# A change to a kernel

A Trainium2 kernel in raw Bass. Each change is traced through the code before it is run; then its result is given, and at the end why.

## The inputs

From the reference program:

~~~python
kernel_name = 'mk_gnn_preln_d1_gnn_r32_f8d3ec'
~~~

The reference program's inputs, by name, type and shape:

~~~text
x: float32 [50000, 128]
src: int32 [25000]
dst: int32 [25000]
L0_gnn_W1_0: float32 [256, 128]
L0_gnn_b1_0: float32 [128]
L0_gnn_W2_0: float32 [128, 128]
L0_gnn_b2_0: float32 [128]
L0_gnn_ln_g0: float32 [128]
L0_gnn_ln_b0: float32 [128]
L0_gnn_W1_1: float32 [256, 128]
L0_gnn_b1_1: float32 [128]
L0_gnn_W2_1: float32 [128, 128]
L0_gnn_b2_1: float32 [128]
L0_gnn_ln_g1: float32 [128]
L0_gnn_ln_b1: float32 [128]
~~~

## The kernel

This version passes the check below. Parts that the changes do not touch are left out, as marked.

~~~python
from contextlib import ExitStack
import concourse.bass as bass
from concourse import mybir
F32 = mybir.dt.float32
I32 = mybir.dt.int32
ALU = mybir.AluOpType
ACT = mybir.ActivationFunctionType
AX = mybir.AxisListType
P = 128
EPS = 1e-5
SLOPE = 0.01
RING = 4
W = 112
PE_ADDS = 2
LAG = 8
FIRST = -3
EARLY = LAG - 3
class Group:
    def __init__(self, i, c):
        self.i, self.c = i, c
        self.static = isinstance(i, int)
        self.slot, self.half = c % RING, c % 2
        self.active = not self.static or 0 <= c < Group.COUNT
        self.last = self.static and c == Group.COUNT - 1
    def __add__(self, k):
        return Group(self.i, self.c + k)
    def __sub__(self, k):
        return Group(self.i, self.c - k)
    @property
    def n(self):
        return self.c if self.static else self.i * RING + self.c
    @property
    def before(self):
        return min(self.n, Group.COUNT) if self.static else self.n
    @property
    def q(self):
        return self.c // RING if self.static else self.i + self.c // RING
    @property
    def n2(self):
        return self.c // 2 if self.static else self.i * 2 + self.c // 2
def build(nc, x, src, dst, weights, out):
    N, D = x.shape
    E = src.shape[0]
    NODE_TILES = -(-N // P)
    ROW = 2 * P
    PAIRS = -(-E // ROW)
    EDGE_TILES = 2 * PAIRS
    NPAD = -(-N // (4 * P)) * 4 * P
    SUM_TILES = NPAD // P + 1
    GROUPS = NPAD // (4 * P)
    assert GROUPS == PAIRS and GROUPS % 2 == 0
    Group.COUNT = GROUPS
    LAST_STEP = GROUPS + LAG + 5
    LOOP_FROM = LAG + 8
    LOOPS = (GROUPS - 3 - LOOP_FROM) // RING
    LAST_LOADS = N // P - (GROUPS - 1) * 4 + 1
    COLS = 16
    LINES = NODE_TILES // COLS + 1
    STARTS = LINES * COLS
    PB, CB = P.bit_length() - 1, COLS.bit_length() - 1
    AHEAD = 448
    PAD = 98304.0
    LAST = N - P
    h_dram = [nc.dram_tensor(f"h{l}_rows", [NPAD, D], F32, kind="Internal").ap() for l in range(2)]
    sums_dram = nc.dram_tensor("sums_rows", [SUM_TILES * P, D], F32, kind="Internal").ap()
    b_dram = nc.dram_tensor("b_rows", [(PAIRS + 1) * ROW, D + 1], F32, kind="Internal").ap()
    starts_dram = nc.dram_tensor("starts", [STARTS], I32, kind="Internal").ap()
    with ExitStack() as ctx:
        def sb(name, shape, dt=F32):
            return ctx.enter_context(nc.sbuf_tensor(name, shape, dt))
        def sem(name):
            return ctx.enter_context(nc.semaphore(name))
        ident = sb("ident", [P, P])
        ones_row = sb("ones_row", [1, P])
        eps_col = sb("eps_col", [P, 1])
# ... lines 76 to 86 left out
        psum = [ctx.enter_context(nc.psum_tensor(f"psum{i}", [P, 4, P], F32)) for i in range(8)]
        blanks_made = sem("blanks_made")
        masks_made = sem("masks_made")
        consts_set = sem("consts_set")
# ... lines 91 to 150 left out
        CONSTS = 13
        FLAG = 4
        row_mean = sb("row_mean", [P, 2])
        biases = sb("biases", [P, 2, 2, D])
        PARTS = 3
        KINDS = 4 * PARTS
# ... lines 157 to 170 left out
        MASKS = 11
        NODE_V = [5, 7, 8]
        EDGE_V, EDGE_T = 13, 6
# ... lines 174 to 181 left out
        w_win = sb("w_win", [P, RING, 4, D + 1])
        w_xf = sb("w_xf", [P, RING, 4, D])
        w_hj = sb("w_hj", [P, 2, 2, D])
        w_h = sb("w_h", [P, RING, 4, D])
        w_hjT = sb("w_hjT", [P, 2, P])
        w_b = sb("w_b", [P, 2, 2, D + 1])
        w_rel = sb("w_rel", [P, 4])
        w_oh = sb("w_oh", [P, RING, 4, P])
        w_ohT = sb("w_ohT", [P, 2, 4, W])
        w_xiT = sb("w_xiT", [P, 4 * W])
        w_z = sb("w_z", [P, 2, 4, D])
        w_hid = sb("w_hid", [P, 2, 4, D])
        w_agT = sb("w_agT", [P, 4 * P])
        w_sq = sb("w_sq", [P, 4, D])
        w_ssq = sb("w_ssq", [P, 2, 4])
        w_scaled = sb("w_scaled", [P, 2, 4, D])
        w_fin = sb("w_fin", [P, 2, 4, D])
        w_pos = sb("w_pos", [P, 2, 4, D])
        w_out = sb("w_out", [P, RING, 4, D])
        w_stats = sb("w_stats", [P, 6, 6])
        w_mean = sb("w_mean", [P, 6, 2])
        w_var = sb("w_var", [P, 10])
        w_root = sb("w_root", [P, 10])
        w_inv = sb("w_inv", [P, 10])
        w_shift = sb("w_shift", [P, 6])
        p_ohT = psum[0][:, :, :].rearrange("p a b -> p (a b)").bitcast(BF16).rearrange("p (a b) -> p a b", a=4)
        p_y, p_h = (psum[4], psum[7]), psum[2]
        oh_b = w_oh[:, :, :, :].rearrange("p s j n -> p (s j n)").bitcast(BF16).rearrange("p (s j n h) -> p s j n h", s=RING, j=4, h=2)
        p_xiT = psum[1][:, :, :].rearrange("p a b -> p (a b)")[:, 0:4 * W]
        p_agT = psum[3][:, :, :].rearrange("p a b -> p (a b)")
        p_hjT, p_b, p_counts = psum[5][:, 0:2, :], psum[6][:, 0:2, :], psum[5][0:KINDS, 2, :]
        def per_layer(name):
            return [sem(f"{name}{l}") for l in range(2)]
        xj_in = [[sem(f"xj_in{l}_{k}") for k in range(RING)] for l in range(2)]
        x_in = [[sem(f"x_in{l}_{k}") for k in range(RING)] for l in range(2)]
        win_in = [[sem(f"win_in{l}_{k}") for k in range(RING)] for l in range(2)]
        xf_in = [sem(f"xf_in{k}") for k in range(RING)]
        b_out = [[sem(f"b_out{l}_{k}") for k in range(2)] for l in range(2)]
        stored = [[sem(f"stored{l}_{k}") for k in range(RING)] for l in range(2)]
        index_made = per_layer("index_made")
        stats_made, means_made, var_made = per_layer("stats_made"), per_layer("means_made"), per_layer("var_made")
        rooted, inv_made, shift_made = per_layer("rooted"), per_layer("inv_made"), per_layer("shift_made")
        hj_made, h_made = per_layer("hj_made"), per_layer("h_made")
        rel_made, oh_made = per_layer("rel_made"), per_layer("oh_made")
        oh_turned, ohT_copied = per_layer("oh_turned"), per_layer("ohT_copied")
        x_selected, xiT_copied = per_layer("x_selected"), per_layer("xiT_copied")
        h_summed, hid_made = per_layer("h_summed"), per_layer("hid_made")
        slope_made, windows_added = sem("slope_made"), per_layer("windows_added")
        aggregated, agT_copied, y_summed = per_layer("aggregated"), per_layer("agT_copied"), per_layer("y_summed")
        squared, scaled = per_layer("squared"), per_layer("scaled")
        biased, sloped, leaked = per_layer("biased"), sem("sloped"), per_layer("leaked")
        hj_turned, hjT_copied = per_layer("hj_turned"), per_layer("hjT_copied")
        b_summed, b_made = per_layer("b_summed"), per_layer("b_made")
        edges_counted, counts_copied = sem("edges_counted"), sem("counts_copied")
        def in_slot(slot):
            return (GROUPS - slot + RING - 1) // RING
        def root_active(l, s):
            return not s.static or (-1 if l == 0 else LAG + 3) <= s.n <= GROUPS + LAG + 2
        def root_count(l, s):
            return s.n + 1 - (-1 if l == 0 else LAG + 3)
        def wait_apart(eng, semaphore, value):
            eng.wait_ge(semaphore, value)
            eng.sem_inc(waited, 1)
        def sp_general(sp):
            def node_step(k, base, n):
                table = x if k == 0 else sums_dram
                sp.dma_start(g_rows[:, 0, :], table[bass.ds(base, P), :]).then_inc(node_in[k], 16)
                if k == 2:
                    sp.dma_start(g_x[:, :], x[bass.ds(base, P), :]).then_inc(node_in[k], 16)
                wait_apart(sp, node_vector[k], NODE_V[k] * n + NODE_V[k])
                target = (h_dram[0], h_dram[1], out)[k]
                sp.dma_start(target[bass.ds(base, P), :], g_node[:, 4, :]).then_inc(node_out[k], 16)
                wait_apart(sp, node_out[k], 16 * n + 16)
            sp.wait_ge(setup_done, 3)
            sp.wait_ge(early_done, 4)
            for half in range(2):
                sp.wait_ge(b_out[0][half], 16 * len(range(half, EARLY - 1, 2)))
            for k in range(3):
                if k:
                    sp.dma_start(sums_dram.rearrange("(t p) d -> p t d", p=P),
                                 g_zero[:, :].unsqueeze(1).to_broadcast([P, SUM_TILES, D])).then_inc(sums_zeroed, 16)
                    sp.wait_ge(edge_out[k - 1], 16 * EDGE_TILES)
# ... lines 264 to 266 left out
        def pool_general(pool):
# ... lines 268 to 270 left out
            for l in range(2):
                pool.wait_ge(node_out[l], 16 * NODE_TILES)
                pool.wait_ge(sums_zeroed, 16 * (l + 1))
                with pool.Fori(0, EDGE_TILES) as t:
                    wait_apart(pool, edge_vector[l], EDGE_V * t + 7)
                    for c, table in enumerate((h_dram[l][0:N, :], h_dram[l][0:N, :], sums_dram)):
                        pool.indirect_dma_start(g_rows[:, c, :], None, table,
                                                bass.IndirectOffsetOnAxis(g_idx[:, c:c + 1], 0)).then_inc(edge_in[l], 16)
                    wait_apart(pool, edge_vector[l], EDGE_V * t + EDGE_V)
                    pool.indirect_dma_start(sums_dram, bass.IndirectOffsetOnAxis(g_idx[:, 2:3], 0),
                                            g_msg[:, 1, :], None).then_inc(edge_out[l], 16)
                    wait_apart(pool, edge_out[l], 16 * t + 16)
        def scalar_general(act):
            act.wait_ge(early_done, 4)
            for k in range(3):
                with act.Fori(0, NODE_TILES) as n:
                    act.wait_ge(node_vector[k], NODE_V[k] * n + 2)
                    nc.scalar.activation(g_root[:, 0:1], g_mean[:, 1:2], ACT.Sqrt,
                                         bias=eps_col[:, 0:1]).then_inc(node_root[k], 1)
        def vector_general(dve):
            dve.wait_ge(early_done, 4)
            def node_steps(k, n, steps):
                def step(ins):
                    steps[0] += 1
                    ins.then_inc(node_vector[k], 1)
                    wait_apart(dve, node_vector[k], NODE_V[k] * n + steps[0])
                dve.wait_ge(node_in[k], (16 if k < 2 else 32) * n + (16 if k < 2 else 32))
                step(nc.vector.bn_stats(g_stats[:, :], g_rows[:, 0, :]))
                step(nc.vector.bn_aggr(g_mean[:, :], g_stats[:, :]))
                dve.wait_ge(node_root[k], n + 1)
                step(nc.vector.reciprocal(g_root[:, 1:2], g_root[:, 0:1]))
                if k == 0:
                    step(nc.vector.tensor_scalar(g_node[:, 0, :], g_rows[:, 0, :], g_mean[:, 0:1], 0.0,
                                                 ALU.subtract, ALU.max))
                    step(nc.vector.tensor_scalar(g_node[:, 4, :], g_node[:, 0, :], g_root[:, 1:2], None, ALU.mult))
                    return
                step(nc.vector.tensor_scalar(g_node[:, 0, :], g_rows[:, 0, :], g_mean[:, 0:1], g_root[:, 1:2],
                                             ALU.subtract, ALU.mult))
                step(nc.vector.tensor_tensor(g_node[:, 1, :], g_node[:, 0, :], vecs[:, k - 1, 2, :], ALU.mult))
                step(nc.vector.tensor_tensor(g_node[:, 2, :], g_node[:, 1, :], vecs[:, k - 1, 3, :], ALU.add))
                last = g_node[:, 4, :] if k == 1 else g_node[:, 3, :]
                step(nc.vector.scalar_tensor_tensor(last, g_node[:, 2, :], SLOPE, g_node[:, 2, :], ALU.mult, ALU.max))
                if k == 2:
                    step(nc.vector.tensor_tensor(g_node[:, 4, :], g_node[:, 3, :], g_x[:, :], ALU.add))
            def edge_steps(l, t):
                count = [0]
                def step(ins):
                    count[0] += 1
                    ins.then_inc(edge_vector[l], 1)
                    wait_apart(dve, edge_vector[l], EDGE_V * t + count[0])
# ... lines 321 to 352 left out
        def tensor_general(pe):
            pe.wait_ge(early_done, 4)
            for l in range(2):
                with pe.Fori(0, EDGE_TILES) as t:
                    def after(dve_steps):
                        pe.wait_ge(edge_vector[l], EDGE_V * t + dve_steps)
# ... lines 359 to 374 left out
                    nc.tensor.matmul(psum[5][:, 0, :], g_same[:, 0, :], g_msg[:, 0, :], start=True,
                                     stop=True).then_inc(edge_tensor[l], 1)
        def need(eng, semaphore, count):
            if not isinstance(count, int) or count > 0:
                eng.wait_ge(semaphore, count)
        def need_apart(eng, semaphore, count):
            if not isinstance(count, int):
                wait_apart(eng, semaphore, count)
            elif count > 0:
                eng.wait_ge(semaphore, count)
        def run_steps(eng, step, first):
            for s in range(first, LOOP_FROM):
                step(Group(0, s))
            with eng.Fori(0, LOOPS) as i:
                for u in range(RING):
                    step(Group(i, LOOP_FROM + u))
            for s in range(LOOP_FROM + RING * LOOPS, LAST_STEP + 1):
                step(Group(0, s))
        def load_nodes(eng, table, to, g, signal):
            if table is x and g.last:
                whole = (N - g.n * 4 * P) // P
                for j in range(whole):
                    eng.dma_start(to[:, g.slot, j, :], x[g.n * 4 * P + j * P:g.n * 4 * P + (j + 1) * P, :]).then_inc(signal[g.slot], 16)
                eng.dma_start(to[0:N % P, g.slot, whole, :], x[N - N % P:N, :]).then_inc(signal[g.slot], 16)
            else:
                eng.dma_start(to[:, g.slot, :, :],
                              table[bass.ds(g.n * (4 * P), 4 * P), :].rearrange("(j p) d -> p j d", p=P)).then_inc(signal[g.slot], 16)
        def store_nodes(eng, l, o):
            if l == 1 and o.last:
                whole = (N - o.n * 4 * P) // P
                eng.dma_start(out[o.n * 4 * P:o.n * 4 * P + whole * P, :].rearrange("(j p) d -> p j d", p=P),
                              w_out[:, o.slot, 0:whole, :]).then_inc(stored[l][o.slot], 16)
                eng.dma_start(out[N - N % P:N, :], w_out[0:N % P, o.slot, whole, :]).then_inc(stored[l][o.slot], 16)
            else:
                eng.dma_start((h_dram[1], out)[l][bass.ds(o.n * (4 * P), 4 * P), :].rearrange("(j p) d -> p j d", p=P),
                              w_out[:, o.slot, :, :]).then_inc(stored[l][o.slot], 16)
        def store_pair(eng, l, e):
            need_apart(eng, b_made[l], e.n + 1)
            eng.dma_start(b_dram[bass.ds(e.n * ROW, ROW), :].rearrange("(k p) d -> p k d", p=P),
                          w_b[:, e.half, :, :]).then_inc(b_out[l][e.half], 16)
        def sp_steps(sp, l):
            nodes = x if l == 0 else h_dram[1]
            starts = [sp.alloc_register(f"start{l}_{j}") for j in range(4)]
            def step(s):
                a = s - LAG
                g = a + 3
                if g.active:
                    need_apart(sp, h_made[l] if l == 0 else x_selected[l], g.n - 3)
                    load_nodes(sp, nodes, w_x, g, x_in[l])
                w = a + 3
                if w.active:
                    sp.load(starts, start_row[0:1, bass.ds(w.n * 4, 4)])
                    need_apart(sp, windows_added[l], w.n - 3)
                    p = w + 2 if not w.static or w.n + 2 < PAIRS else Group(0, PAIRS - 1)
                    need_apart(sp, b_out[l][0], (p.n2 + 1) * 16)
                    need_apart(sp, b_out[l][1], ((p + 1).n2) * 16)
                    for j in range(4):
                        at = sp.snap(starts[j], min_val=0, max_val=E)
                        sp.dma_start(w_win[0:W, w.slot, j, :], b_dram[bass.ds(at, W), :]).then_inc(win_in[l][w.slot], 16)
                e, o = s - 1, a - 6
                if l == 0 and e.active:
                    store_pair(sp, l, e)
                if o.active:
                    need_apart(sp, leaked[l], o.n + 1)
                    store_nodes(sp, l, o)
            return step
        def all_stored(sp, l):
            for slot in range(RING):
                sp.wait_ge(stored[l][slot], 16 * in_slot(slot) + (16 if l == 1 and slot == (GROUPS - 1) % RING else 0))
            for half in range(2):
                sp.wait_ge(b_out[l][half], 16 * (PAIRS // 2))
        def pool_steps(pool, l):
            table = x if l == 0 else h_dram[1][0:N, :]
            b_all = vecs[:, l, 3, :].unsqueeze(1).to_broadcast([P, 4, D])
            def step(s):
                e, e1, a = s + 3, s + 1, s - LAG
                f = a - 3
                if l == 0 and e1.active:
                    need_apart(pool, shift_made[l], root_count(l, s))
                    need_apart(pool, hj_turned[l], e1.n - 1)
                    for k in range(2):
                        last = pool.tensor_scalar(w_hj[:, e1.half, k, :], w_xj[:, e1.slot, k, :], w_inv[:, k:k + 1],
                                                  w_shift[:, k:k + 1], ALU.mult, ALU.add)
                    last.then_inc(hj_made[l], 1)
                if f.active:
                    need_apart(pool, leaked[l] if l == 0 else sloped, f.n - 1)
                    need_apart(pool, scaled[l], f.n + 1)
                    pool.tensor_tensor(w_fin[:, f.half, :, :], w_scaled[:, f.half, :, :], b_all, ALU.add).then_inc(biased[l], 1)
                if e.active:
                    if not e.static or e.n >= RING:
                        need_apart(pool, xj_in[l][e.slot], e.q * 32)
                    pool.tensor_copy(w_idx[:, e.slot, :], src_cols[:, bass.ds(e.n * 2, 2)]).then_inc(index_made[l], 1)
                    need_apart(pool, hj_made[l] if l == 0 else hj_turned[l], e.n - 3)
                    need_apart(pool, index_made[l], e.n + 1)
                    for k in range(2):
                        pool.indirect_dma_start(w_xj[:, e.slot, k, :], None, table,
                                                bass.IndirectOffsetOnAxis(w_idx[:, e.slot, k:k + 1], 0)).then_inc(xj_in[l][e.slot], 16)
            return step
        def scalar_steps(act, l):
            selected = ACT.Relu if l == 0 else ACT.Copy
            def normalise(n, first):
                for j in range(first, first + 2):
                    last = nc.scalar.activation(w_h[:, n.slot, j, :], w_x[:, n.slot, j, :], ACT.Identity,
                                                bias=w_shift[:, 2 + j:3 + j], scale=w_inv[:, 2 + j:3 + j])
                return last
            def take_roots(s):
                if root_active(l, s):
                    act.wait_ge(var_made[l], root_count(l, s))
                    cols = slice(0, 10) if l == 0 else slice(6, 10)
                    nc.scalar.activation(w_root[:, cols], w_var[:, cols], ACT.Sqrt).then_inc(rooted[l], 1)
            def step(s):
                e, a = s, s - LAG
                t, n, g, q, eb = a + 1, a + 2, a - 1, a - 2, s - 1
                if a.active:
                    act.wait_ge(x_selected[l], a.n + 1)
                    need(act, h_summed[l], a.n)
                    nc.scalar.activation(w_xiT[:, :], p_xiT[:, :], selected).then_inc(xiT_copied[l], 1)
                if eb.active:
                    if not eb.static or eb.n >= 2:
                        act.wait_ge(b_out[l][eb.half], eb.n2 * 16)
                    nc.scalar.activation(w_b[:, eb.half, :, D], dst_cols[:, bass.ds(eb.n * 2, 2)], ACT.Copy)
                    act.wait_ge(b_summed[l], eb.n + 1)
                    nc.scalar.activation(w_b[:, eb.half, :, 0:D], p_b, ACT.Copy).then_inc(b_made[l], 1)
                if l == 0 and t.active:
                    normalise(t, 2).then_inc(h_made[l], 1)
                take_roots(s)
                if g.active:
                    act.wait_ge(aggregated[l], g.n + 1)
                    need(act, y_summed[l], g.n)
                    nc.scalar.activation(w_agT[:, :], p_agT[:, :], ACT.Copy).then_inc(agT_copied[l], 1)
                if l == 0 and t.active:
                    act.wait_ge(edges_counted, t.n + 1)
                    if e.active:
                        act.wait_ge(hj_turned[l], e.n + 1)
                    nc.scalar.activation(edge_counts[:, bass.ds(t.n * P, P)], p_counts, ACT.Copy).then_inc(counts_copied, 1)
                if e.active:
                    act.wait_ge(hj_turned[l], e.n + 1)
                    need(act, b_summed[l], e.n)
                    nc.scalar.activation(w_hjT[:, :, :], p_hjT, selected).then_inc(hjT_copied[l], 1)
                if l == 0 and a.active:
                    act.wait_ge(h_summed[l], a.n + 1)
                    need(act, hid_made[l], a.n - 1)
                    nc.scalar.activation(w_z[0:W, a.half, 0:PE_ADDS, :], p_h[0:W, 0:PE_ADDS, :], ACT.Copy,
                                         scale=SLOPE).then_inc(slope_made, 1)
                if l == 0 and n.active:
                    act.wait_ge(shift_made[l], root_count(l, s))
                    need(act, x_selected[l], n.n - 3)
                    normalise(n, 0)
                if t.active:
                    act.wait_ge(oh_turned[l], t.n + 1)
                    need(act, x_selected[l], t.n - 1)
                    nc.scalar.activation(w_ohT[:, t.half, :, :], p_ohT[:, :, 0:W], ACT.Copy).then_inc(ohT_copied[l], 1)
                if q.active:
                    act.wait_ge(y_summed[l], q.n + 1)
                    for j in range(4):
                        last = nc.scalar.activation(w_sq[:, j, :], p_y[q.half][:, j, :], ACT.Square,
                                                    accum_out=w_ssq[:, q.half, j:j + 1])
                    last.then_inc(squared[l], 1)
                if l == 1:
                    v = a - 3
                    if eb.active:
                        store_pair(act, l, eb)
                    if v.active:
                        need_apart(act, leaked[l], v.n - 3)
                        load_nodes(act, x, w_xf, v, xf_in)
            return step
        def vector_steps(dve, l):
            g_all = vecs[:, l, 2, :]
            def leaky(o):
                if o.active:
                    dve.wait_ge(biased[l], o.n + 1)
                    if l == 0:
                        if not o.static or o.n >= RING:
                            dve.wait_ge(stored[l][o.slot], o.q * 16)
                        to, signal = w_out[:, o.slot, :, :], leaked[l]
                    else:
                        need(dve, leaked[l], o.n - 1)
                        to, signal = w_pos[:, o.half, :, :], sloped
                    nc.vector.scalar_tensor_tensor(to, w_fin[:, o.half, :, :], SLOPE, w_fin[:, o.half, :, :], ALU.mult,
                                                   ALU.max).then_inc(signal, 1)
            def step(s):
                e, a = s, s - LAG
                e1, a2, f, o = s + 1, a + 2, a - 3, a - 4
                norm_pair, norm_nodes = l == 0 and e1.active, l == 0 and a2.active
                if norm_pair:
                    dve.wait_ge(xj_in[l][e1.slot], (e1.q + 1) * 32)
                    for k in range(2):
                        last = nc.vector.bn_stats(w_stats[:, k, :], w_xj[:, e1.slot, k, :])
                if norm_nodes:
                    dve.wait_ge(x_in[l][a2.slot], (a2.q + 1) * 16 + (LAST_LOADS * 16 - 16 if a2.last else 0))
                    for j in range(4):
                        last = nc.vector.bn_stats(w_stats[:, 2 + j, :], w_x[:, a2.slot, j, :])
                if norm_pair or norm_nodes:
                    last.then_inc(stats_made[l], 1)
                if a2.active:
                    dve.wait_ge(win_in[l][a2.slot], (a2.q + 1) * 64)
                    need(dve, oh_made[l], a2.n)
                    nc.vector.tensor_scalar(w_rel[0:W, :], w_win[0:W, a2.slot, :, D], group_neg[0:W, bass.ds(a2.n, 1)], None,
                                            ALU.add).then_inc(rel_made[l], 1)
                if norm_pair or norm_nodes:
                    need_apart(dve, stats_made[l], root_count(l, s))
                if norm_pair or norm_nodes:
                    lo, hi = (0 if norm_pair else 2), (6 if norm_nodes else 2)
                    for k in range(lo, hi):
                        last = nc.vector.bn_aggr(w_mean[:, k, :], w_stats[:, k, :])
                    last.then_inc(means_made[l], 1)
                if f.active:
                    dve.wait_ge(squared[l], f.n + 1)
                    last_var = nc.vector.tensor_scalar(w_var[:, 6:10], w_ssq[:, f.half, :], 1.0 / D, EPS, ALU.mult, ALU.add)
                if a2.active:
                    need(dve, y_summed[l], a2.n - 3)
                    dve.wait_ge(rel_made[l], a2.n + 1)
                    nc.vector.tensor_tensor(w_oh[0:W, a2.slot, :, :], node_iota[0:W, :, :],
                                            w_rel[0:W, :].unsqueeze(2).to_broadcast([W, 4, P]), ALU.is_equal).then_inc(oh_made[l], 1)
                if norm_pair or norm_nodes:
                    dve.wait_ge(means_made[l], root_count(l, s))
                    last_var = nc.vector.tensor_scalar(w_var[:, lo:hi], w_mean[:, lo:hi, 1], EPS, None, ALU.add)
                if root_active(l, s):
                    last_var.then_inc(var_made[l], 1)
                leaky(o)
                if root_active(l, s):
                    dve.wait_ge(rooted[l], root_count(l, s))
                    if l == 0:
                        need(dve, hj_made[l], e1.before)
                        need(dve, h_made[l], a2.before)
                    cols = slice(0, 10) if l == 0 else slice(6, 10)
                    nc.vector.reciprocal(w_inv[:, cols], w_root[:, cols]).then_inc(inv_made[l], 1)
                    dve.wait_ge(inv_made[l], root_count(l, s))
                if norm_pair or norm_nodes:
                    nc.vector.scalar_tensor_tensor(w_shift[:, :], w_mean[:, :, 0], -1.0, w_inv[:, 0:6], ALU.mult,
                                                   ALU.mult).then_inc(shift_made[l], 1)
                if f.active:
                    need(dve, biased[l], f.n - 1)
                    for j in range(4):
                        last = nc.vector.scalar_tensor_tensor(w_scaled[:, f.half, j, :], p_y[f.half][:, j, :], w_inv[:, 6 + j:7 + j],
                                                              g_all, ALU.mult, ALU.mult)
                    last.then_inc(scaled[l], 1)
                added = PE_ADDS if l == 0 else 0
                if a.active:
                    dve.wait_ge(h_summed[l], a.n + 1)
                    if added:
                        dve.wait_ge(slope_made, a.n + 1)
                    need(dve, hid_made[l], a.n - 1)
                    nc.vector.tensor_tensor(w_z[0:W, a.half, added:4, :], p_h[0:W, added:4, :], w_win[0:W, a.slot, added:4, 0:D],
                                            ALU.add).then_inc(windows_added[l], 1)
                if l == 1 and o.active:
                    dve.wait_ge(sloped, o.n + 1)
                    if not o.static or o.n >= RING:
                        dve.wait_ge(stored[l][o.slot], o.q * 16)
                    dve.wait_ge(xf_in[o.slot], (o.q + 1) * 16 + (LAST_LOADS * 16 - 16 if o.last else 0))
                    nc.vector.tensor_tensor(w_out[:, o.slot, :, :], w_pos[:, o.half, :, :], w_xf[:, o.slot, :, :],
                                            ALU.add).then_inc(leaked[l], 1)
                if a.active:
                    need(dve, aggregated[l], a.n - 1)
                    if added:
                        nc.vector.tensor_tensor(w_hid[0:W, a.half, 0:added, :], p_h[0:W, 0:added, :], w_z[0:W, a.half, 0:added, :],
                                                ALU.max)
                    dve.wait_ge(windows_added[l], a.n + 1)
                    nc.vector.scalar_tensor_tensor(w_hid[0:W, a.half, added:4, :], w_z[0:W, a.half, added:4, :], SLOPE,
                                                   w_z[0:W, a.half, added:4, :], ALU.mult, ALU.max).then_inc(hid_made[l], 1)
            return step
        def tensor_steps(pe, l):
            w1b = w1[l][:, 1, :]
            def step(s):
                e, a = s, s - LAG
                t, g = a + 1, a - 1
                if a.active:
                    pe.wait_ge(ohT_copied[l], a.n + 1)
                    need(pe, xiT_copied[l], a.n)
                    if l == 0:
                        pe.wait_ge(h_made[l], a.n + 1)
                    else:
                        pe.wait_ge(x_in[l][a.slot], (a.q + 1) * 16)
                    for j in range(4):
                        rows = w_h[:, a.slot, j, :] if l == 0 else w_x[:, a.slot, j, :]
                        last = nc.tensor.matmul(p_xiT[:, j * W:(j + 1) * W], rows, w_ohT[:, a.half, j, :], start=True, stop=True)
                    last.then_inc(x_selected[l], 1)
                if g.active:
                    pe.wait_ge(hid_made[l], g.n + 1)
                    need(pe, agT_copied[l], g.n)
                    for j in range(4):
                        last = nc.tensor.matmul(p_agT[:, j * P:(j + 1) * P], w_hid[0:W, g.half, j, :], w_oh[0:W, g.slot, j, :],
                                                start=True, stop=True)
                    last.then_inc(aggregated[l], 1)
                if l == 0 and t.active:
                    need(pe, counts_copied, t.n)
                    need(pe, hjT_copied[l], e.before)
                    for j in range(4):
                        last = nc.tensor.matmul(p_counts, tile_ones[:, j, :], oh_b[0:W, t.slot, j, :, 1], start=(j == 0), stop=(j == 3))
                    last.then_inc(edges_counted, 1)
                if e.active:
                    if l == 0:
                        need(pe, counts_copied, t.n)
                        pe.wait_ge(hj_made[l], e.n + 1)
                    else:
                        pe.wait_ge(xj_in[l][e.slot], (e.q + 1) * 32)
                    need(pe, hjT_copied[l], e.n)
                    for k in range(2):
                        rows = w_hj[:, e.half, k, :] if l == 0 else w_xj[:, e.slot, k, :]
                        last = nc.tensor.transpose(p_hjT[:, k, :], rows, ident[:, :])
                    last.then_inc(hj_turned[l], 1)
                if a.active:
                    pe.wait_ge(xiT_copied[l], a.n + 1)
                    need(pe, hid_made[l], a.n)
                    for j in range(4):
                        with_window = l == 0 and j < PE_ADDS
                        last = nc.tensor.matmul(p_h[0:W, j, :], w_xiT[:, j * W:(j + 1) * W], w1d[l][:, :], start=True,
                                                stop=not with_window)
                        if with_window:
                            last = nc.tensor.matmul(p_h[0:W, j, :], ident[0:W, 0:W], w_win[0:W, a.slot, j, 0:D], start=False, stop=True)
                    last.then_inc(h_summed[l], 1)
                if e.active:
                    need(pe, b_made[l], e.n)
                    if e.static:
                        pe.wait_ge(biases_made, l + 1)
# ... lines 690 to 695 left out
                if t.active:
                    pe.wait_ge(oh_made[l], t.n + 1)
                    need(pe, ohT_copied[l], t.n)
                    for j in range(4):
                        last = nc.tensor.transpose(p_ohT[:, j, 0:W], oh_b[0:W, t.slot, j, :, 1], ident_b[0:W, 0:W])
                    last.then_inc(oh_turned[l], 1)
                if g.active:
                    if l == 0:
                        pe.wait_ge(counts_copied, g.n + 1)
                    need(pe, scaled[l], g.n - 1)
                    nc.tensor.matmul(p_y[g.half][:, :, :], edge_counts[:, bass.ds(g.n * P, P)], b2_block[:, l, :, :], start=True, stop=False)
                    pe.wait_ge(agT_copied[l], g.n + 1)
# ... lines 708 to 710 left out
                    last.then_inc(y_summed[l], 1)
            return step
        block = ctx.enter_context(nc.Block())
        @block.sync
# ... lines 715 to 798 left out
        def _(act):
            pair_step = scalar_steps(act, 0)
            act.wait_ge(cols_made, 4)
            for s in range(FIRST, EARLY):
                pair_step(Group(0, s))
            act.sem_inc(early_done, 1)
            act.wait_ge(flag_made, 1)
            ok = act.value_load(flag[0:1, 0:1], min_val=0, max_val=1)
            with act.If(ok == 1):
                run_steps(act, pair_step, EARLY)
                run_steps(act, scalar_steps(act, 1), FIRST)
            with act.Else():
                scalar_general(act)
        @block.vector
        def _(dve):
            nc.vector.memset(eps_col[:, :], EPS).then_inc(consts_set, 1)
            nc.vector.memset(g_zero[:, :], 0.0).then_inc(consts_set, 1)
            nc.vector.memset(ones_row[:, :], 1.0).then_inc(consts_set, 1)
            nc.vector.memset(ones_col[:, :], 1.0).then_inc(consts_set, 1)
            nc.vector.memset(part_ones[:, :], 1.0).then_inc(consts_set, 1)
            nc.vector.memset(below_col[:, :, COLS:COLS + 1], 1.0).then_inc(consts_set, 1)
            nc.vector.memset(w_var[:, :], 1.0).then_inc(consts_set, 1)
            nc.vector.memset(w_mean[:, :, :], 0.0).then_inc(consts_set, 1)
            nc.vector.memset(w_x[:, :, :, :], 0.0).then_inc(consts_set, 1)
            nc.vector.memset(tile_ones[:, :, :], 0.0).then_inc(counted, 1)
            dve.wait_ge(counted, 1)
            for j in range(4):
                nc.vector.memset(tile_ones[:, j, PARTS * j:PARTS * (j + 1)], 1.0).then_inc(consts_set, 1)
            hands = [0]
            def step(ins):
                hands[0] += 1
                ins.then_inc(hand, 1)
                dve.wait_ge(hand, hands[0])
            dve.wait_ge(edges_loaded, 96)
            nc.vector.tensor_copy(edge_rows_f[:, :, :], edge_rows[:, :, :]).then_inc(edges_cast, 1)
            step(nc.vector.tensor_copy(next_rows[:, :], next_in[:, :]))
            dve.wait_ge(edges_cast, 1)
            step(nc.vector.tensor_tensor(down[:, :], edge_rows_f[:, 1, :], next_rows[:, :], ALU.is_gt))
            nc.vector.tensor_reduce(downs[:, :], down[:, :], AX.X, ALU.add).then_inc(downs_made, 1)
            dve.wait_ge(turned, 1)
            for k in range(2):
                nc.vector.tensor_copy(src_cols[:, k:EDGE_TILES:2], psum[k][:, 0, 0:PAIRS]).then_inc(cols_made, 1)
                nc.vector.tensor_copy(dst_cols[:, k:EDGE_TILES:2], psum[k][:, 1, 0:PAIRS]).then_inc(cols_made, 1)
# ... lines 842 to 844 left out
            step(nc.vector.tensor_copy(dst_int[:, 0, :], dst_cols[:, :]))
            nc.vector.tensor_scalar(dst_int[:, 1, :], dst_int[:, 0, :], PB + CB, None, ALU.arith_shift_right).then_inc(parts_made, 1)
            nc.vector.tensor_scalar(dst_int[:, 2, :], dst_int[:, 0, :], PB, COLS - 1, ALU.arith_shift_right,
                                    ALU.bitwise_and).then_inc(parts_made, 1)
            dve.wait_ge(parts_made, 2)
            step(nc.vector.tensor_copy(dst_part[:, :, :], dst_int[:, 1:3, :]))
            def compare(half):
                ts = slice(half * PAIRS, (half + 1) * PAIRS)
                for to, part, width, op in ((in_line, 0, LINES, ALU.is_equal), (below_col, 1, COLS, ALU.is_lt)):
                    last = nc.vector.tensor_tensor(to[:, ts, 0:width], dst_part[:, part, ts].unsqueeze(2).to_broadcast([P, PAIRS, width]),
                                                   number[:, 0:width].unsqueeze(1).to_broadcast([P, PAIRS, width]), op)
                last.then_inc(counted, 1)
            def derive_weights(l):
                nc.vector.tensor_tensor(w1d[l][:, :], w1[l][:, 0, :], w1[l][:, 1, :], ALU.subtract).then_inc(cols_made, 1)
                step(nc.vector.tensor_copy(vecs[:, l, :, :], psum[2 + l][:, :, :]))
                for whole, less in ((w2[l][:, :], w2c[l][:, :]), (vecs[:, l, 1, :], biases[:, l, 1, :])):
                    step(nc.vector.tensor_reduce(row_mean[:, 0:1], whole, AX.X, ALU.add))
                    step(nc.vector.tensor_scalar(row_mean[:, 1:2], row_mean[:, 0:1], 1.0 / D, None, ALU.mult))
                    step(nc.vector.tensor_scalar(less, whole, row_mean[:, 1:2], None, ALU.subtract))
                step(nc.vector.tensor_copy(biases[:, l, 0, :], vecs[:, l, 0, :]))
                step(nc.vector.tensor_copy(bias_parts[:, 0, :, :], biases[0:KINDS, l, :, :]))
                step(nc.vector.tensor_tensor(bias_rest[:, :, :], biases[0:KINDS, l, :, :], bias_parts[:, 0, :, :], ALU.subtract))
                step(nc.vector.tensor_copy(bias_parts[:, 1, :, :], bias_rest[:, :, :]))
                step(nc.vector.tensor_tensor(bias_parts[:, 2, :, :], bias_rest[:, :, :], bias_parts[:, 1, :, :], ALU.subtract))
                step(nc.vector.tensor_scalar(bias_rows[:, l, :, :], bias_parts[:, 0, :, :], kind_mask[:, 0:1], None, ALU.mult))
                for p in range(1, PARTS):
                    last = nc.vector.scalar_tensor_tensor(bias_rows[:, l, :, :], bias_parts[:, p, :, :], kind_mask[:, p:p + 1],
                                                          bias_rows[:, l, :, :], ALU.mult, ALU.add)
                    step(last)
                nc.vector.tensor_tensor(b2_block[:, l, :, :], bias_rows[:, l, 1, :].unsqueeze(1).to_broadcast([KINDS, 4, D]),
                                        tile_mask[:, :].unsqueeze(2).to_broadcast([KINDS, 4, D]), ALU.mult).then_inc(biases_made, 1)
            nc.vector.tensor_reduce(tile_mask[:, :], part_mask[:, :, :], AX.X, ALU.add)
            step(nc.vector.tensor_reduce(kind_mask[:, :], part_mask[:, :, :].rearrange("r j p -> r p j"), AX.X, ALU.add))
            pair_step = vector_steps(dve, 0)
            compare(0)
# ... lines 880 to 887 left out
            step(nc.vector.tensor_copy(line_counts[:, :], psum[0][0:LINES, 0, 0:1]))
            nc.vector.tensor_scalar(start_table[:, :], psum[7][0:LINES, 0, 0:COLS], line_counts[:, :], None,
                                    ALU.add).then_inc(table_made, 1)
            dve.wait_ge(weights_loaded, 16 * 12)
            derive_weights(0)
# ... lines 893 to 897 left out
            step(nc.vector.tensor_reduce(bad[:, 0:2], excess[:, :, :], AX.X, ALU.max))
            step(nc.vector.tensor_scalar(bad[:, 2:3], bad[:, 0:1], float(W), None, ALU.is_le))
            step(nc.vector.tensor_scalar(bad[:, 3:4], bad[:, 1:2], float(AHEAD), bad[:, 2:3], ALU.is_le, ALU.mult))
            step(nc.vector.tensor_scalar(bad[:, 4:5], psum[4][0:1, 0, 0:1], 0.0, bad[:, 3:4], ALU.is_equal, ALU.mult))
# ... lines 902 to 905 left out
            pair_step(Group(0, EARLY - 1))
            dve.wait_ge(consts_set, CONSTS)
            dve.wait_ge(cols_made, 7)
            nc.vector.memset(g_root[:, :], 0.0).then_inc(setup_done, 3)
# ... lines 910 to 919 left out
        def _(pe):
# ... lines 921 to 926 left out
            last.then_inc(turned, 1)
            pe.wait_ge(consts_set, CONSTS)
            pe.wait_ge(weights_loaded, 16 * 12)
            for l in range(2):
# ... lines 931 to 953 left out
def kernel(x, src, dst, L0_gnn_W1_0, L0_gnn_b1_0, L0_gnn_W2_0, L0_gnn_b2_0, L0_gnn_ln_g0, L0_gnn_ln_b0,
# ... lines 955 to 963 left out
    for name, a in given.items():
        a = _np.ascontiguousarray(a)
        arrays[f"in_{name}"] = a
        aps[name] = nc.dram_tensor(f"in_{name}", a.shape, mybir.dt.from_np(a.dtype), kind="ExternalInput").ap()
    out = nc.dram_tensor("out", list(aps["x"].shape), F32, kind="ExternalOutput").ap()
# ... lines 969 to 973 left out
~~~

## The check

Each version is built for the chip and then run in the instruction-level simulator with its race detector on. The run must end, and the outputs must be finite and agree with the reference within bounds. A version can fail by a data race, a semaphore race, a deadlock, NaN or inf, wrong values, a read of memory that it has not written, or a refusal by the build. The simulator fills memory that was never written with NaN and refuses most reads of bytes that still belong to an earlier tile.

## Change 1, to the kernel above

~~~diff
--- before.py
+++ after.py
@@ -200,7 +200,6 @@
         w_out = sb("w_out", [P, RING, 4, D])
         w_stats = sb("w_stats", [P, 6, 6])
         w_mean = sb("w_mean", [P, 6, 2])
-        w_var = sb("w_var", [P, 10])
         w_root = sb("w_root", [P, 10])
         w_inv = sb("w_inv", [P, 10])
         w_shift = sb("w_shift", [P, 6])
@@ -219,7 +218,7 @@
         b_out = [[sem(f"b_out{l}_{k}") for k in range(2)] for l in range(2)]
         stored = [[sem(f"stored{l}_{k}") for k in range(RING)] for l in range(2)]
         index_made = per_layer("index_made")
-        stats_made, means_made, var_made = per_layer("stats_made"), per_layer("means_made"), per_layer("var_made")
+        stats_made, means_made = per_layer("stats_made"), per_layer("means_made")
         rooted, inv_made, shift_made = per_layer("rooted"), per_layer("inv_made"), per_layer("shift_made")
         hj_made, h_made = per_layer("hj_made"), per_layer("h_made")
         rel_made, oh_made = per_layer("rel_made"), per_layer("oh_made")
@@ -239,6 +238,9 @@
             return not s.static or (-1 if l == 0 else LAG + 3) <= s.n <= GROUPS + LAG + 2
         def root_count(l, s):
             return s.n + 1 - (-1 if l == 0 else LAG + 3)
+        def rows_normalised(l, s):
+            pair, nodes = l == 0 and (s + 1).active, l == 0 and (s - LAG + 2).active
+            return (0 if pair else 2), (6 if nodes else 2)
         def wait_apart(eng, semaphore, value):
             eng.wait_ge(semaphore, value)
             eng.sem_inc(waited, 1)
@@ -479,11 +481,21 @@
                 return last
             def take_roots(s):
                 if root_active(l, s):
-                    act.wait_ge(var_made[l], root_count(l, s))
-                    cols = slice(0, 10) if l == 0 else slice(6, 10)
-                    nc.scalar.activation(w_root[:, cols], w_var[:, cols], ACT.Sqrt).then_inc(rooted[l], 1)
+                    lo, hi = rows_normalised(l, s)
+                    f = s - LAG - 3
+                    need(act, inv_made[l], root_count(l, s) - 1)
+                    if lo < hi:
+                        act.wait_ge(means_made[l], root_count(l, s))
+                        last = nc.scalar.activation(w_root[:, lo:hi], w_mean[:, lo:hi, 1], ACT.Sqrt, bias=eps_col[:, 0:1])
+                    if f.active:
+                        act.wait_ge(squared[l], f.n + 1)
+                        last = nc.scalar.activation(w_root[:, 6:10], w_ssq[:, f.half, :], ACT.Sqrt, bias=eps_col[:, 0:1],
+                                                    scale=1.0 / D)
+                    last.then_inc(rooted[l], 1)
             def step(s):
                 e, a = s, s - LAG
+                if l == 1:
+                    take_roots(s)
                 t, n, g, q, eb = a + 1, a + 2, a - 1, a - 2, s - 1
                 if a.active:
                     act.wait_ge(x_selected[l], a.n + 1)
@@ -497,7 +509,8 @@
                     nc.scalar.activation(w_b[:, eb.half, :, 0:D], p_b, ACT.Copy).then_inc(b_made[l], 1)
                 if l == 0 and t.active:
                     normalise(t, 2).then_inc(h_made[l], 1)
-                take_roots(s)
+                if l == 0:
+                    take_roots(s)
                 if g.active:
                     act.wait_ge(aggregated[l], g.n + 1)
                     need(act, y_summed[l], g.n)
@@ -574,23 +587,15 @@
                 if norm_pair or norm_nodes:
                     need_apart(dve, stats_made[l], root_count(l, s))
                 if norm_pair or norm_nodes:
-                    lo, hi = (0 if norm_pair else 2), (6 if norm_nodes else 2)
+                    lo, hi = rows_normalised(l, s)
                     for k in range(lo, hi):
                         last = nc.vector.bn_aggr(w_mean[:, k, :], w_stats[:, k, :])
                     last.then_inc(means_made[l], 1)
-                if f.active:
-                    dve.wait_ge(squared[l], f.n + 1)
-                    last_var = nc.vector.tensor_scalar(w_var[:, 6:10], w_ssq[:, f.half, :], 1.0 / D, EPS, ALU.mult, ALU.add)
                 if a2.active:
                     need(dve, y_summed[l], a2.n - 3)
                     dve.wait_ge(rel_made[l], a2.n + 1)
                     nc.vector.tensor_tensor(w_oh[0:W, a2.slot, :, :], node_iota[0:W, :, :],
                                             w_rel[0:W, :].unsqueeze(2).to_broadcast([W, 4, P]), ALU.is_equal).then_inc(oh_made[l], 1)
-                if norm_pair or norm_nodes:
-                    dve.wait_ge(means_made[l], root_count(l, s))
-                    last_var = nc.vector.tensor_scalar(w_var[:, lo:hi], w_mean[:, lo:hi, 1], EPS, None, ALU.add)
-                if root_active(l, s):
-                    last_var.then_inc(var_made[l], 1)
                 leaky(o)
                 if root_active(l, s):
                     dve.wait_ge(rooted[l], root_count(l, s))
@@ -817,7 +822,7 @@
             nc.vector.memset(ones_col[:, :], 1.0).then_inc(consts_set, 1)
             nc.vector.memset(part_ones[:, :], 1.0).then_inc(consts_set, 1)
             nc.vector.memset(below_col[:, :, COLS:COLS + 1], 1.0).then_inc(consts_set, 1)
-            nc.vector.memset(w_var[:, :], 1.0).then_inc(consts_set, 1)
+            nc.vector.memset(w_root[:, :], 1.0).then_inc(consts_set, 1)
             nc.vector.memset(w_mean[:, :, :], 0.0).then_inc(consts_set, 1)
             nc.vector.memset(w_x[:, :, :, :], 0.0).then_inc(consts_set, 1)
             nc.vector.memset(tile_ones[:, :, :], 0.0).then_inc(counted, 1)
~~~

### Trace

1. The diff, in order.
   - `w_var` (10 columns, SBUF) and the semaphores `var_made` go.
   - A helper `rows_normalised(l, s)` is added, giving `lo, hi`.
   - `take_roots` now waits on `inv_made`, `means_made` and `squared`. It reads `w_mean[:, lo:hi, 1]` and `w_ssq[:, f.half, :]` with bias `eps_col`, and writes `w_root` in one or two activations.
   - For layer 1, `take_roots` moves to the head of the scalar step; layer 0 keeps its place.
   - The vector engine loses two `tensor_scalar` instructions, the waits on `squared` and `means_made`, and the `var_made` increment. `lo, hi` come from the helper.
   - The setup memset of `w_var` becomes one of `w_root`.

2. Do the helper's ranges match the vector step's, and is `last` always bound?
   - Layer 0: pairs are active for s = -1..G-2, nodes for s = 6..G+5, and f = s-11 for s = 11..G+10. That gives (0,2) at s = -1, (0,6) at s = 16, (2,6) at s = G-1, and (2,2) from s = G+6, where f is active.
   - Layer 1: always (2,2), and roots are active from s = 11 to G+10, exactly f = 0..G-1.
   - Inside the loop s runs from 16 to below G-3, and a non-static group counts as active, which is true there. Every active step therefore issues at least one activation.

3. Does the `means_made` count agree? It rises once per step with a pair or node part, first at s = -1, and `root_count` is s+2: 1 at s = -1, 18 at s = 16, G+7 at s = G+5. No later step waits on it, because `lo < hi` is false.

4. Does the first read see written bytes?
   - At s = -1 the scalar engine reads `w_mean[:, 0:2, 1]` after `means_made` = 1, and `eps_col`, the vector engine's first memset. The increment that is waited for comes from a much later vector instruction, and the Trainium skill (PSUM page) calls the vector and scalar queues strict FIFO. The vector engine also waits on its own later `hand` steps in between.
   - The reciprocal reads all ten columns of `w_root`, while only 0:2 are written at s = -1. The other eight hold 1.0 from the new memset.
   - Memset to the scalar engine's write is ordered through `means_made`, and back to the vector read through `rooted`. `consts_set` still receives 9 + 4 = 13 increments, so `CONSTS` holds.

5. Removed wait `means_made` on the vector engine: does the shift instruction, which reads `w_mean[:, :, 0]`, now read bn_aggr output with nothing in between? The Vector page warns that the pipeline flush does not make a same-engine read-after-write safe, so a real wait is needed. In that step the vector engine executes `dve.wait_ge(rooted[l], root_count(l, s))`. The scalar engine increments `rooted` only after its own `means_made` wait whenever `lo < hi`. The chain is complete on each step where the shift runs.

6. Removed wait `squared`: `w_scaled` reads `p_y[f.half]`, the bank that ScalarE reads for Square, a PSUM collision if both are at it together. Every step with f active is a root-active step. `rooted` there follows `act.wait_ge(squared[l], f.n + 1)`, and the vector engine waits on `rooted` before the scaling loop. The next Square, group f+1, uses the other of banks 4 and 7.

7. `w_mean` overwrites: bn_aggr of step s+1 against the scalar read of step s. The vector engine has passed `rooted` for step s before its reciprocal, hence before step s+1 begins. Where two activations are issued, `rooted` sits on the second; the FIFO engine finishes the first no later.

8. `w_root` overwrites: the scalar engine at step s writes while the reciprocal of step s-1 may be reading. `need(act, inv_made[l], root_count(l, s) - 1)` demands that reciprocal: 0 (skipped) at s = -1, 1 at s = 0, 17 at s = 16. The two activations of one step write disjoint columns, lo:hi and 6:10.
   - Layer change: the first layer 1 write, at s = 11, has no `inv_made` wait. Is the last layer 0 reciprocal ordered before it? The scalar engine has already waited for `aggregated[1]` of group 0. PE issued that after `hid_made[1]`, which the vector engine gives only in layer 1, after all of layer 0. That settles it.

9. `w_ssq`: group q = s-10 is squared late in scalar step s, and group f = s-11 is read in `take_roots`. At s = 11 that is group 0, whose `squared` = 1 was raised at s = 10, and the scalar engine waits for it before reading, so the accumulator result has landed. Rewriting the same half, group f+2, needs `y_summed` of f+2. That needs `scaled` count f+1, that is group f, scaled after `rooted` f. So the read is over.

10. Can the moved layer 1 call hang?
   - `squared` f.n+1 was issued by the scalar engine's own preceding step.
   - `inv_made` needs the vector reciprocal of step s-1. Before it stand `win_in` for group s-7, `y_summed` through group s-11, `rooted` of s-1 and `biased` through group s-13.
   - PE computes `y_summed` of group s-11 in its step s-2, fed by scalar steps already done.
   - The windows need pair stores near s-4; the scalar engine has stored pairs up to s-2 by the end of step s-1.
   - `xf_in` for vector step s-2 (group s-14) was loaded at scalar step s-3.
   - No link leads to scalar step s or later. In layer 0 the new waits ask for an earlier vector point than `var_made` did, so no cycle forms there.

11. Values and legality. Sqrt of (mean-square sum times 1/D plus EPS), and of variance plus EPS, are the former quantities. Columns not refreshed keep old positive roots, as `w_var` kept old variances. Inputs are strided fp32 SBUF views with a [P,1] bias and an immediate scale, and ACTIVATE takes such operands. SBUF shrinks.

12. Later readers of `w_inv` and `w_shift` are guarded by unchanged waits: `hj_made` e1.before, `h_made` a2.before, `shift_made`. The halves normalised at scalar step s before `take_roots` use the previous step's shift, and the vector engine waits for them before its next reciprocal. Parts of `tensor_steps` and the setup are left out; no printed line still uses `w_var` or `var_made`.

13. Weighing. The riskiest access is the scalar write of `w_root` against the previous reciprocal, closed by the `inv_made` wait, with the layer change closed through `aggregated[1]`. The shift's dropped `means_made` wait is carried by `rooted`. Nothing found leads to a failure, so the forecast is a pass.

Verdict before the run: it passes the check (chance of passing: 88 in 100).

### Result

The version failed with a data race.

~~~text
RaceCondition: Single-core race (core 0)
READ(w_oh) without proper synchronization with prior op WRITE(w_oh) which is DVE instruction #137, but this READ is only synchronized with DVE instructions through #136.
Prior Instruction I-5771 : DVE TensorTensor wait:S[rel_made0]>=1 out=[dt.float32@w_oh_set:[[2048, 112], [1, 512]]] in=[dt.float32@node_iota_set:[[512, 112], [1, 512]], dt.float32@w_rel_set:[[4, 112], [1, 4], [0, 128]]] op=AluOpType.is_equal  update:S[oh_made0]++1
Current Instruction I-8347 :  PE Matmult wait:S[hjT_copied0]>=7 out=[dt.float32@psum5_set+256:[[512, 12], [1, 128]]] in=[dt.bfloat16@w_oh_set+1:[[4096, 112], [2, 128]], dt.bfloat16@tile_ones_set:[[48, 112], [1, 12]]] start_tensor_calc=True stop_tensor_calc=False tile_size=(128, 32) tile_position=(0, 0) 
~~~

## Trying a fix

The message names the write of w_oh, DVE #137, the is_equal that raises oh_made0, and PE's p_counts matmul behind hjT_copied0 >= 7. That is group 0: written in vector step 6 (a2 = s - 6), read in tensor step 7 (t = s - 7, e.before = 7). PE waits on oh_made only further down, before the transposes. Previously scalar step 6 waited for var_made, raised after the w_oh write, before it raised hjT_copied to 7 or, in later steps, counts_copied to t.n. The change makes take_roots wait on means_made, raised before that write, and on an older inv_made, so the indirect order is gone; its `act.wait_ge(means_made[l], root_count(l, s))` set this off. The counting matmuls must wait for oh_made at t.n + 1 themselves. Delaying rooted would undo the point. The other printed w_oh readers follow PE's existing oh_made wait.

~~~diff
--- before.py
+++ after.py
@@ -665,4 +665,5 @@
                     need(pe, counts_copied, t.n)
                     need(pe, hjT_copied[l], e.before)
+                    pe.wait_ge(oh_made[l], t.n + 1)
                     for j in range(4):
                         last = nc.tensor.matmul(p_counts, tile_ones[:, j, :], oh_b[0:W, t.slot, j, :, 1], start=(j == 0), stop=(j == 3))
~~~

The added wait orders every counting matmul after the w_oh write of its own group, in the straight steps, the loop and the tail. It asks for vector step s - 1, which the old chain through var_made also demanded, so no cycle should arise, and no count or buffer changes. The remaining risk is another access, perhaps on a left-out line, that leaned on var_made; the printed w_root, w_mean, w_ssq and p_y chains recount as closed. Chance of passing: 88 in 100.

The patched version passed the check.

The run confirms the wait as the cure; the patched version was not run on a chip. The cause says of later steps that "the indirect order is gone", but from t = 1 on `ohT_copied` at a.n + 1 still carries it through scalar step s - 1's `shift_made` wait. Only t = 0 was open. Later waits are redundant, and at t = 0 the old order asked for at least as much, so nothing is given up.

## Why change 1 failed

The rule comes from the code and the message: for a reader on another engine, the chain of waits must include the write. For t = 0, the old `var_made` wait carried it at second hand. No `ohT_copied` wait helps there, since a is not yet active. By the Trainium skill's architecture overview, engines synchronise only through semaphores, so a chip could count from stale or half-written one-hot rows; whether it does depends on timing.

The trace in hindsight. No step asked what else the scalar engine's removed `var_made` wait ordered. Steps 5 and 6 followed the waits dropped on the vector engine and found both carried by `rooted`. For the scalar side, step 10 saw that "the new waits ask for an earlier vector point than `var_made` did" and used it only to rule out a cycle. The same fact can weaken an ordering that PE inherits from the scalar engine.

Step 12 then called later readers guarded, but covered only readers of `w_inv` and `w_shift`. On the steps where `take_roots` waits on `means_made`, listing what the vector engine issues between that increment and the old `var_made` gives one surviving instruction, the `w_oh` write. Of its printed PE readers, the transpose waits on `oh_made` and the matmul into `p_agT` on the later `hid_made`; the counting matmul, placed before the transpose, has neither wait for its group. Step 13 therefore ranked the wrong access as riskiest. The counts in steps 2, 3, 8 and 10 hold on recount.

To carry over. When a wait moves to an earlier increment of the same engine, list what that engine reads and writes between the two points. For each such access, check that every later conflicting access on other engines is still ordered after it by its own wait or through a remaining chain, the first iteration included.
